# A change to a kernel

A Trainium2 kernel in Tile for eight cores. Each change is traced through the code before it is run; then its result is given, and at the end why.

## The inputs

From the reference program:

~~~python
kernel_name = 'mk_conv_seq_d2_conv_nchw512_r2_19dfc5'
~~~

The reference program's inputs, by name, type and shape, before any split over the cores:

~~~text
x: bfloat16 [16, 256, 32, 32]
L0_conv_gn_w: bfloat16 [256]
L0_conv_gn_b: bfloat16 [256]
L0_conv_qkv_w: bfloat16 [768, 256]
L0_conv_qkv_b: bfloat16 [768]
L0_conv_proj_w: bfloat16 [256, 256]
L0_conv_proj_b: bfloat16 [256]
L1_conv_router_w: bfloat16 [8, 256]
L1_conv_router_b: bfloat16 [8]
L1_conv_w1: bfloat16 [8, 64, 256, 1, 1]
L1_conv_w2: bfloat16 [8, 64, 64, 3, 3]
L1_conv_w3: bfloat16 [8, 256, 64, 1, 1]
L1_conv_g1: bfloat16 [64]
L1_conv_b1: bfloat16 [64]
L1_conv_m1: bfloat16 [64]
L1_conv_v1: bfloat16 [64]
L1_conv_g2: bfloat16 [64]
L1_conv_b2: bfloat16 [64]
L1_conv_m2: bfloat16 [64]
L1_conv_v2: bfloat16 [64]
L1_conv_g3: bfloat16 [256]
L1_conv_b3: bfloat16 [256]
L1_conv_m3: bfloat16 [256]
L1_conv_v3: bfloat16 [256]
~~~

## The kernel

This version passes the check below.

~~~python
import numpy as np
from concourse import mybir, bass
from concourse.libnrt import (PhysicalAddress, get_dma_mask_from_physical,
                              logical_to_physical_core_id)
DT = mybir.dt.bfloat16
F32 = mybir.dt.float32
ALU = mybir.AluOpType
ACT = mybir.ActivationFunctionType
ET = mybir.EngineType
def input_shard_spec():
    return {"x": (("core_a", "core_b", "hbm"), None, None, None)}
def phys_of(logical, node):
    return PhysicalAddress.from_phys(
        logical_to_physical_core_id(logical, node, trn_type="TRN2"), node_id=node)
class Kern:
    def __init__(self, tc, ins, outs):
        self.tc, self.nc, self.ins, self.out = tc, tc.nc, ins, outs[0]
    def evac(self, eng, out, in_, bias=None, relu=False, accum=None):
        nc = self.nc
        if eng == "a":
            func = ACT.Relu if relu else (ACT.Identity if bias is not None else ACT.Copy)
            kw = {}
            if bias is not None:
                kw["bias"] = bias
            if accum is not None:
                kw["accum_out"] = accum
            nc.scalar.activation(out, in_, func, **kw)
        else:
            if bias is None:
                nc.vector.tensor_copy(out, in_)
            elif relu:
                nc.vector.tensor_scalar(out, in_, bias, 0.0, ALU.add, ALU.max)
            elif accum is not None:
                nc.vector.tensor_scalar(out, in_, bias, None, ALU.add, ALU.add, accum_out=accum)
            else:
                nc.vector.tensor_scalar(out, in_, bias, None, ALU.add)
    def setup(self):
        nc, ins, cp, wp = self.nc, self.ins, self.const, self.work
        x = ins["x"]
        self.x = [cp.tile([128, 2, 1024], DT, name=f"x{i}") for i in range(2)]
        xq = [nc.sync, nc.scalar]
        for t in range(2):
            xq[t].dma_start(out=self.x[0][:, t], in_=x[0, t * 128:(t + 1) * 128].rearrange("p h w -> p (h w)"))
        eye = nc.inline_tensor(np.eye(128, dtype=np.float32), name="c_eye")
        d64 = (np.arange(128)[:, None] % 64 == np.arange(128)[None, :] % 64).astype(np.float32)
        bd = (np.arange(128)[:, None] // 8 == np.arange(128)[None, :] // 8).astype(np.float32) / 8.0
        d64t = nc.inline_tensor(d64, name="c_d64")
        bdt = nc.inline_tensor(bd, name="c_bd")
        self.ident = cp.tile([128, 128], DT, name="ident")
        self.d64 = cp.tile([128, 128], DT, name="d64")
        self.bd = cp.tile([128, 128], F32, name="bd")
        va = cp.tile([16, 128], DT, name="va")
        vb = cp.tile([64, 128], DT, name="vb")
        qw = cp.tile([128, 6, 256], DT, name="qw")
        warm = cp.tile([128, 512], DT, name="warm")
        nc.vector.memset(warm[:], 0.0)
        nc.gpsimd.dma_start(self.ident[:], eye[:])
        nc.sync.dma_start(out=qw[:], in_=ins["L0_conv_qkv_w"].rearrange("(k p) c -> p k c", p=128))
        nc.sync.dma_start(out=self.bd[:], in_=bdt[:])
        nc.sync.dma_start(out=va[0:2], in_=ins["L0_conv_gn_w"].rearrange("(k c) -> k c", c=128))
        nc.sync.dma_start(out=va[2:4], in_=ins["L0_conv_gn_b"].rearrange("(k c) -> k c", c=128))
        nc.sync.dma_start(out=va[4:10], in_=ins["L0_conv_qkv_b"].rearrange("(k c) -> k c", c=128))
        nc.sync.dma_start(out=va[10:12], in_=ins["L0_conv_proj_b"].rearrange("(k c) -> k c", c=128))
        nc.sync.dma_start(out=self.x[1][:], in_=x[1].rearrange("(t p) h w -> p t (h w)", p=128))
        nc.gpsimd.dma_start(self.d64[:], d64t[:])
        self.pw = pw = cp.tile([128, 2, 256], DT, name="pw")
        nc.sync.dma_start(out=pw[:], in_=ins["L0_conv_proj_w"].rearrange("(k p) c -> p k c", p=128))
        r = 0
        for n in ("g3", "b3", "m3", "v3"):
            nc.sync.dma_start(out=vb[r:r + 2], in_=ins["L1_conv_" + n].rearrange("(k c) -> k c", c=128))
            r += 2
        for n in ("g1", "b1", "m1", "v1", "g2", "b2", "m2", "v2"):
            for h in range(2):
                nc.sync.dma_start(out=vb[r:r + 1, h * 64:(h + 1) * 64], in_=ins["L1_conv_" + n].rearrange("(k c) -> k c", k=1))
            r += 1
        for t in range(2):
            nc.sync.dma_start(out=vb[r:r + 8], in_=ins["L1_conv_router_w"][:, t * 128:(t + 1) * 128])
            r += 8
        nvb = r
        rb = cp.tile([1, 8], DT, name="rb")
        nc.sync.dma_start(out=rb[:], in_=ins["L1_conv_router_b"].rearrange("(k c) -> k c", k=1))
        w1r = cp.tile([128, 4, 256], DT, name="w1r")
        w2r = cp.tile([128, 4, 576], DT, name="w2r")
        w3r = cp.tile([128, 8, 2, 64], DT, name="w3r")
        for t in range(2):
            nc.sync.dma_start(out=w3r[:, :, t], in_=ins["L1_conv_w3"][:, t * 128:(t + 1) * 128].rearrange("e p i a b -> p e (i a b)"))
        nc.sync.dma_start(out=w1r[:], in_=ins["L1_conv_w1"].rearrange("(k e) o i a b -> (e o) k (i a b)", e=2))
        nc.sync.dma_start(out=w2r[:], in_=ins["L1_conv_w2"].rearrange("(k e) o i a b -> (e o) k (i a b)", e=2))
        self.onesf = cp.tile([128, 128], F32, name="onesf")
        nc.gpsimd.memset(self.onesf[:], 1.0)
        self.onesb = cp.tile([128, 1], DT, name="onesb")
        nc.gpsimd.memset(self.onesb[:], 1.0)
        self.mhalf = cp.tile([128, 8], F32, name="mhalf")
        nc.gpsimd.memset(self.mhalf[:], -0.5)
        self.v = {i: wp.tile([128, 8, 4, 65], DT, name="v", bufs=2) for i in range(2)}
        for i in range(2):
            nc.gpsimd.memset(self.v[i][:, :, :, 64:65], 1.0)
        def warmup(n, rhs):
            ps = self.psM.tile([128, 512], F32, name="M", tag="M")
            for _ in range(n):
                nc.tensor.matmul(ps[:], warm[:, 0:128], rhs, start=True, stop=True)
        warmup(8, warm[:])
        x0 = self.x[0]
        mv = self.mv[0]
        junk = wp.tile([128, 1024], DT, name="junk")
        nc.scalar.activation(junk[:], x0[:, 1], ACT.Copy, scale=1.0 / 1024, accum_out=mv[:, 1, 0:1])
        nc.scalar.activation(junk[:], x0[:, 1], ACT.Square, scale=1.0 / 32, accum_out=mv[:, 1, 1:2])
        self.gn_stats(0, (0,))
        wT_ps = [self.psS.tile([128, 1024], DT, name="S", tag="S") for _ in range(2)]
        self.wT = [cp.tile([128, 768], DT, name=f"wT{t}") for t in range(2)]
        for t in range(2):
            for k in range(6):
                nc.tensor.transpose(wT_ps[t][:, k * 128:(k + 1) * 128], qw[:, k, t * 128:(t + 1) * 128], self.ident[:])
        g = self.gn_groups(0)
        self.evac("a", self.wT[0][:], wT_ps[0][:, 0:768])
        va_ps = self.psM.tile([128, 16], DT, name="M", tag="M")
        nc.tensor.transpose(va_ps[:, 0:12], va[0:12], self.ident[0:12, 0:12])
        warmup(6, warm[:])
        rstd = self.gn_rstd(g)
        self.vA = cp.tile([128, 12], F32, name="vA")
        self.evac("v", self.vA[:], va_ps[:, 0:12])
        self.evac("a", self.wT[1][:], wT_ps[1][:, 0:768])
        self.gn_apply(0, g, rstd)
        self.late = (pw, vb, nvb, rb, w1r, w2r, w3r)
    def late_small(self):
        nc, cp = self.nc, self.const
        pw, vb, nvb, rb, w1r, w2r, w3r = self.late
        vps = self.psM.tile([128, 64], DT, name="M", tag="M")
        nc.tensor.transpose(vps[:, 0:nvb], vb[0:nvb], self.ident[0:nvb, 0:nvb])
        vB = cp.tile([128, 64], F32, name="vB")
        self.evac("v", vB[:, 0:nvb], vps[:, 0:nvb])
        self.rwT = vB[:, 16:32].rearrange("p (k e) -> p k e", k=2)
        self.rwb = cp.tile([128, 2, 8], DT, name="rwb")
        nc.gpsimd.tensor_copy(self.rwb[:], self.rwT)
        gv = cp.tile([128, 4, 4], F32, name="gv")
        for i in range(4):
            nc.gpsimd.tensor_copy(gv[:, i, 0:2], vB[:, 2 * i:2 * i + 2])
            nc.gpsimd.tensor_copy(gv[:, i, 2:3], vB[:, 8 + i:9 + i])
            nc.gpsimd.tensor_copy(gv[:, i, 3:4], vB[:, 12 + i:13 + i])
        sc = cp.tile([128, 4], F32, name="bnsc")
        self.bnt = cp.tile([128, 4], F32, name="bnt")
        nc.gpsimd.tensor_scalar(sc[:], gv[:, 3], 1.0, 1e-5, ALU.mult, ALU.add)
        nc.gpsimd.tensor_tensor(sc[:], sc[:], self.mhalf[:, 0:4], ALU.pow)
        nc.gpsimd.tensor_mul(sc[:], sc[:], gv[:, 0])
        nc.gpsimd.tensor_mul(self.bnt[:], sc[:], gv[:, 2])
        nc.gpsimd.tensor_sub(self.bnt[:], gv[:, 1], self.bnt[:])
        w3s = cp.tile([128, 2, 8, 64], DT, name="w3s")
        self.w3s = w3s
        for t in range(2):
            nc.gpsimd.tensor_scalar(w3s[:, t], w3r[:, :, t], sc[:, t:t + 1], 1.0, ALU.mult, ALU.mult)
        self.w1 = cp.tile([128, 4, 256], DT, name="w1")
        self.w2 = cp.tile([128, 4, 9, 64], DT, name="w2")
        nc.gpsimd.tensor_scalar(self.w1[:], w1r[:], sc[:, 2:3], 1.0, ALU.mult, ALU.mult)
        for k in range(4):
            nc.gpsimd.tensor_scalar(self.w2[:, k], w2r[:, k].rearrange("p (i t) -> p t i", t=9), sc[:, 3:4], 1.0,
                                    ALU.mult, ALU.mult)
        self.h1 = [cp.tile([128, 34 * 34 + 8], DT, name=f"h1_{i}") for i in range(2)]
        for i in range(2):
            nc.gpsimd.memset(self.h1[i][:], 0.0)
    def late_pT(self):
        nc, cp, pw = self.nc, self.const, self.pw
        pps = self.psM.tile([128, 2, 256], DT, name="M", tag="M")
        self.pT = cp.tile([128, 2, 256], DT, name="pT")
        for t in range(2):
            for k in range(2):
                nc.tensor.transpose(pps[:, t, k * 128:(k + 1) * 128], pw[:, k, t * 128:(t + 1) * 128], self.ident[:])
        self.evac("v", self.pT[:], pps[:])
    def late_router(self):
        nc, cp = self.nc, self.const
        rb = self.late[3]
        ps = self.psM.tile([128, 2, 8], F32, name="M", tag="M")
        for ct in range(2):
            for k in range(2):
                nc.tensor.matmul(ps[:, ct], self.pw[:, k, ct * 128:(ct + 1) * 128], self.rwb[:, k], start=(k == 0), stop=(k == 1))
        self.MT = cp.tile([128, 2, 8], F32, name="MT")
        nc.vector.tensor_scalar(self.MT[:], ps[:], 1.0 / 1024, None, ALU.mult)
        self.B0 = cp.tile([128, 8], F32, name="B0")
        nc.gpsimd.memset(self.B0[:], 0.0)
        nc.gpsimd.tensor_copy(self.B0[0:1], rb[:])
        vb1k = cp.tile([128, 2], F32, name="vb1k")
        nc.gpsimd.tensor_scalar(vb1k[:], self.vA[:, 8:10], 1024.0, 0.0, ALU.mult, ALU.add)
        for hp in range(2):
            nc.vector.scalar_tensor_tensor(self.B0[:], self.MT[:, hp], vb1k[:, hp:hp + 1], self.B0[:], ALU.mult, ALU.add)
    def base(self, img):
        nc, wp = self.nc, self.work
        mp = wp.tile([128, 2], F32, name="mp", bufs=2)
        nc.vector.tensor_tensor(mp[:], self.mv[img][:, :, 0], self.vA[:, 10:12], ALU.add)
        b = self.B0
        for k in range(2):
            self.bases[img] = wp.tile([128, 8], F32, name=f"base{k}", bufs=2)
            nc.vector.scalar_tensor_tensor(self.bases[img][:], self.rwT[:, k], mp[:, k:k + 1], b[:], ALU.mult, ALU.add)
            b = self.bases[img]
        self.pr[img] = b
    def late_w3T(self, ks):
        nc = self.nc
        for k in ks:
            ps = self.psM.tile([128, 2, 128], DT, name="M", tag="M")
            for t in range(2):
                nc.tensor.transpose(ps[:, t], self.w3s[:, t, 2 * k:2 * k + 2], self.ident[:])
            self.evac("v", self.w3T[:, k].rearrange("p (t o) -> p t o", t=2), ps[:])
    def gn_stats(self, img, ts):
        nc, wp, x, mv = self.nc, self.work, self.x[img], self.mv[img]
        for t in ts:
            st = wp.tile([128, 2, 6], F32, name="gnst", bufs=2)
            ma = wp.tile([128, 2], F32, name="gnma", bufs=2)
            for c in range(2):
                nc.vector.bn_stats(st[:, c], x[:, t, c * 512:(c + 1) * 512])
            nc.vector.bn_aggr(ma[:], st[:])
            nc.vector.scalar_tensor_tensor(mv[:, t, 1:2], ma[:, 0:1], ma[:, 0:1], ma[:, 1:2], ALU.mult, ALU.add)
            nc.vector.tensor_copy(mv[:, t, 0:1], ma[:, 0:1])
    def gn_groups(self, img):
        gps = self.psM.tile([128, 2, 2], F32, name="M", tag="M")
        self.nc.tensor.matmul(gps[:], self.bd[:], self.mv[img][:], start=True, stop=True)
        return gps
    def gn_rstd(self, gps):
        nc, wp = self.nc, self.work
        g = wp.tile([128, 2, 2], F32, name="gng", bufs=2)
        nc.vector.tensor_copy(g[:], gps[:])
        m2 = wp.tile([128, 2], F32, name="gnm2", bufs=2)
        var = wp.tile([128, 2], F32, name="gnvar", bufs=2)
        nc.vector.tensor_tensor(m2[:], g[:, :, 0], g[:, :, 0], ALU.mult)
        nc.vector.scalar_tensor_tensor(var[:], g[:, :, 1], 1e-5, m2[:], ALU.add, ALU.subtract)
        nc.vector.tensor_scalar(var[:], var[:], 1e-5, None, ALU.max)
        nc.gpsimd.tensor_tensor(var[:], var[:], self.mhalf[:, 0:2], ALU.pow)
        return g, var
    def gn_apply(self, img, gps, rstd):
        nc, wp, x = self.nc, self.work, self.x[img]
        g, var = rstd
        scl = wp.tile([128, 2], F32, name="gnscl", bufs=2)
        sh = wp.tile([128, 2], F32, name="gnsh", bufs=2)
        nc.vector.tensor_mul(scl[:], var[:], self.vA[:, 0:2])
        nc.vector.scalar_tensor_tensor(sh[:], g[:, :, 0], -1.0, scl[:], ALU.mult, ALU.mult)
        nc.vector.tensor_add(sh[:], sh[:], self.vA[:, 2:4])
        self.xn[img] = xn = wp.tile([128, 2, 1024], DT, name="xn", bufs=2)
        for mh in range(2):
            for t in range(2):
                c = slice(mh * 512, mh * 512 + 512)
                nc.vector.tensor_scalar(xn[:, t, c], x[:, t, c], scl[:, t:t + 1], sh[:, t:t + 1], ALU.mult, ALU.add)
    def gn1(self):
        g = self.gn_groups(1)
        self.gn_apply(1, g, self.gn_rstd(g))
    def qk(self, img, oc, mh, eng="v"):
        nc, xn = self.nc, self.xn[img]
        dst = (self.q if oc < 2 else self.k)[img]
        ps = self.psM.tile([128, 512], F32, name="M", tag="M")
        for t in range(2):
            nc.tensor.matmul(ps[:], self.wT[t][:, oc * 128:(oc + 1) * 128], xn[:, t, mh * 512:(mh + 1) * 512],
                             start=(t == 0), stop=(t == 1))
        self.evac(eng, dst[:, oc % 2, mh * 512:(mh + 1) * 512], ps[:], bias=self.vA[:, 4 + oc:5 + oc])
    def vproj(self, img, j):
        nc, xn, v = self.nc, self.xn[img], self.v[img]
        ps = self.psM.tile([128, 2, 256], F32, name="M", tag="M")
        for i in range(2):
            for t in range(2):
                nc.tensor.matmul(ps[:, i], xn[:, t, (j + i) * 128:(j + i + 1) * 128], self.wT[t][:, 512:768],
                                 start=(t == 0), stop=(t == 1))
        self.evac("v", v[:, j:j + 2, :, 0:64], ps[:].rearrange("p j (h d) -> p j h d", h=4))
    def attn_S(self, img, hp, mh, j):
        nc = self.nc
        S = self.psS.tile([128, 2, 512], F32, name="S", tag="S")
        q, k = self.q[img], self.k[img]
        for h in range(2):
            r = slice(h * 64, h * 64 + 64)
            nc.tensor.matmul(S[:, h], k[r, hp, j * 128:(j + 1) * 128], q[r, hp, mh * 512:(mh + 1) * 512],
                             start=True, stop=True)
        P = self.pP.tile([128, 2, 512], DT, name="P")
        nc.scalar.activation(P[:], S[:], ACT.Exp, scale=0.125)
        return P
    def attn_AV(self, img, hp, mh, j, P):
        nc = self.nc
        if j == 0:
            self.av = self.psA.tile([128, 2, 512], F32, name="A", tag="A")
        v = self.v[img]
        for h in range(2):
            for mt in range(4):
                nc.tensor.matmul(self.av[:, h, mt * 65:mt * 65 + 65], P[:, h, mt * 128:(mt + 1) * 128],
                                 v[:, j, hp * 2 + h], start=(j == 0 and mt == 0), stop=(j == 7 and mt == 3))
    def attn_norm(self, img, hp, mh):
        nc, wp = self.nc, self.work
        rec = self.rec[img][:, mh * 2 + hp]
        av = self.av[:, :, 0:260].rearrange("p h (m d) -> p h m d", d=65)
        nc.vector.reciprocal(rec, av[:, :, :, 64:65])
        on = wp.tile([128, 4, 2, 64], DT, name="on", bufs=2)
        for h in range(2):
            nc.vector.tensor_tensor(on[:, :, h], av[:, h, :, 0:64], rec[:, h].to_broadcast([128, 4, 64]), ALU.mult)
        return on
    def attn_cs(self, img, hp, on):
        nc, wp = self.nc, self.work
        cs = self.psM.tile([128, 1], F32, name="M", tag="M")
        for mt in range(4):
            nc.tensor.matmul(cs[:], on[:, mt], self.onesb[:], start=(mt == 0), stop=(mt == 3))
        pr = wp.tile([128, 8], F32, name=f"pr{img}", bufs=4)
        nc.vector.scalar_tensor_tensor(pr[:], self.MT[:, hp], cs[:], self.pr[img][:], ALU.mult, ALU.add)
        self.pr[img] = pr
    def attn_tr(self, img, hp, mh, on, eng="v"):
        nc = self.nc
        tp = self.psM.tile([128, 512], DT, name="M", tag="M")
        for mt in range(4):
            nc.tensor.transpose(tp[:, mt * 128:(mt + 1) * 128], on[:, mt], self.ident[:])
        self.evac(eng, self.oT[img][:, hp, mh * 512:(mh + 1) * 512], tp[:], bias=self.vA[:, 8 + hp:9 + hp])
    def flag(self, img):
        nc, wp = self.nc, self.work
        rec = self.rec[img][:].rearrange("p u h m o -> p (u h m o)")
        low = wp.tile([128, 32], F32, name="glow")
        cnt = wp.tile([128, 1], F32, name="gcnt")
        good = wp.tile([128, 32], F32, name="ggood")
        nc.vector.tensor_scalar(low[:], rec, 1e25, None, ALU.is_le)
        nc.vector.scalar_tensor_tensor(good[:], rec, 1e-25, low[:], ALU.is_ge, ALU.mult, accum_out=cnt[:])
        ps = self.psM.tile([1, 1], F32, name="M", tag="M")
        nc.tensor.matmul(ps[:], cnt[:], self.onesf[:, 0:1], start=True, stop=True)
        n = wp.tile([1, 1], mybir.dt.int32, name="gn_ok", bufs=2)
        nc.vector.tensor_copy(n[:], ps[:])
        self.flags[img] = nc.values_load(n[0:1, 0:1], min_val=0, max_val=4096)
    def guard_rows(self, img, hp, mh, h, mt, on):
        nc, wp = self.nc, self.work
        q, k, v = self.q[img], self.k[img], self.v[img]
        r = slice(h * 64, h * 64 + 64)
        m = slice(mh * 512 + mt * 128, mh * 512 + mt * 128 + 128)
        mx = wp.tile([128, 3], F32, name="gmx")
        S = [self.psM.tile([128, 512], F32, name="M", tag="M") for _ in range(2)]
        for c in range(2):
            nc.tensor.matmul(S[c][:], q[r, hp, m], k[r, hp, c * 512:(c + 1) * 512], start=True, stop=True)
            nc.vector.tensor_reduce(mx[:, c:c + 1], S[c][:], mybir.AxisListType.X, ALU.max)
        nc.vector.tensor_tensor(mx[:, 2:3], mx[:, 0:1], mx[:, 1:2], ALU.max)
        nc.vector.tensor_scalar(mx[:, 2:3], mx[:, 2:3], -0.125, None, ALU.mult)
        P = wp.tile([128, 8, 128], DT, name="gP")
        for c in range(2):
            nc.scalar.activation(P[:, 4 * c:4 * c + 4], S[c][:].rearrange("p (j n) -> p j n", j=4), ACT.Exp,
                                 scale=0.125, bias=mx[:, 2:3])
        tp = self.psM.tile([128, 8, 128], DT, name="M", tag="M")
        for j in range(8):
            nc.tensor.transpose(tp[:, j], P[:, j], self.ident[:])
        PT = wp.tile([128, 8, 128], DT, name="gPT")
        nc.vector.tensor_copy(PT[:], tp[:])
        av = self.psM.tile([128, 65], F32, name="M", tag="M")
        for j in range(8):
            nc.tensor.matmul(av[:], PT[:, j], v[:, j, hp * 2 + h], start=(j == 0), stop=(j == 7))
        rec = wp.tile([128, 1], F32, name="grec")
        nc.vector.reciprocal(rec[:], av[:, 64:65])
        nc.vector.tensor_scalar(on[:, mt, h], av[:, 0:64], rec[:], None, ALU.mult)
    def guard(self, img):
        tc, wp = self.tc, self.work
        with tc.If(self.flags[img] < 4096, preferred_fallthrough_block=False):
            self.pr[img] = self.bases[img]
            for mh in range(2):
                for hp in range(2):
                    on = wp.tile([128, 4, 2, 64], DT, name="gon")
                    for h in range(2):
                        for mt in range(4):
                            self.guard_rows(img, hp, mh, h, mt, on)
                    self.attn_cs(img, hp, on)
                    self.attn_tr(img, hp, mh, on)
                for oc in range(2):
                    self.proj(img, mh, oc)
            for _ in self.conv(img):
                pass
    def proj(self, img, mh, oc):
        nc = self.nc
        oT, x, x1 = self.oT[img], self.x[img], self.x1[img]
        ps = self.psM.tile([128, 512], F32, name="M", tag="M")
        cols = slice(mh * 512, mh * 512 + 512)
        for t in range(2):
            nc.tensor.matmul(ps[:], self.pT[:, t, oc * 128:(oc + 1) * 128], oT[:, t, cols], start=(t == 0), stop=(t == 1))
        nc.vector.scalar_tensor_tensor(x1[:, oc, cols], ps[:], self.vA[:, 10 + oc:11 + oc], x[:, oc, cols], ALU.add, ALU.add)
    def router(self, img):
        nc, wp = self.nc, self.work
        lg = self.psM.tile([128, 4], F32, name="M", tag="M")
        pr = self.pr[img][:].rearrange("p (k e) -> p e k", e=2)
        for h in range(2):
            nc.tensor.matmul(lg[h * 64:h * 64 + 64], self.onesf[:, 0:64], pr[:, h], start=True, stop=True)
        rs = wp.tile([128, 4], F32, name="rs")
        nc.scalar.activation(rs[:], lg[:], ACT.Tanh, scale=0.5)
        nc.vector.tensor_scalar(rs[:], rs[:], 0.5, 0.5, ALU.mult, ALU.add)
        self.R = wp.tile([128, 4, 128], DT, name="R")
        for k in range(4):
            nc.vector.tensor_scalar(self.R[:, k], self.d64[:], rs[:, k:k + 1], None, ALU.mult)
    def mix1(self, eng="v"):
        nc = self.nc
        self.W1 = self.work.tile([128, 2, 128], DT, name="W1")
        ps = self.psM.tile([128, 2, 128], F32, name="M", tag="M")
        for t in range(2):
            for k in range(4):
                nc.tensor.matmul(ps[:, t], self.w1[:, k, t * 128:(t + 1) * 128], self.R[:, k], start=(k == 0), stop=(k == 3))
        self.evac(eng, self.W1[:], ps[:])
    def mix2(self):
        nc = self.nc
        self.W2 = self.work.tile([128, 6, 64], DT, name="W2")
        ps = self.psM.tile([128, 6, 64], F32, name="M", tag="M")
        for kh in range(3):
            for k in range(4):
                nc.tensor.matmul(ps[:, kh], self.w2[:, k, 3 * kh:3 * kh + 2], self.R[:, k, 0:64], start=(k == 0), stop=(k == 3))
        yield
        for kh in range(3):
            for k in range(4):
                nc.tensor.matmul(ps[0:64, 3 + kh], self.w2[:, k, 3 * kh + 2], self.R[:, k, 0:64], start=(k == 0), stop=(k == 3))
        self.evac("v", self.W2[:, 0:3], ps[:, 0:3])
        self.evac("v", self.W2[0:64, 3:6], ps[0:64, 3:6])
        yield
    def mix3(self, eng="v"):
        nc = self.nc
        self.W3 = self.work.tile([128, 256], DT, name="W3")
        ps = self.psM.tile([128, 256], F32, name="M", tag="M")
        for k in range(4):
            nc.tensor.matmul(ps[:], self.R[:, k], self.w3T[:, k], start=(k == 0), stop=(k == 3))
        self.evac(eng, self.W3[:], ps[:])
    def conv1(self, img, mh, tail):
        nc, x1 = self.nc, self.x1[img]
        h1v = self.h1v[img]
        ps = self.psM.tile([128, 512], F32, name="M", tag="M")
        for t in range(2):
            nc.tensor.matmul(ps[:], self.W1[:, t], x1[:, t, mh * 512:(mh + 1) * 512], start=(t == 0), stop=(t == 1))
        psv = ps[:].rearrange("p (r c) -> p r c", c=32)
        r0 = 1 + mh * 16
        self.evac("v", h1v[0:64, r0:r0 + 16, 1:33], psv[0:64], bias=self.bnt[0:64, 2:3], relu=True)
        self.evac("a" if tail else "v", h1v[64:128, r0:r0 + 16, 0:32], psv[64:128], bias=self.bnt[64:128, 2:3], relu=True)
    def conv2(self, img, tail):
        nc = self.nc
        h1v = self.h1v[img]
        ps = self.psM.tile([128, 512], F32, name="M", tag="M")
        for i in range(6):
            kh = i % 3
            for c in range(2):
                r0 = kh + 16 * c
                if i < 3:
                    lhsT, rhs = self.W2[:, kh], h1v[:, r0:r0 + 16, 0:32]
                else:
                    lhsT, rhs = self.W2[0:64, 3 + kh], h1v[0:64, r0:r0 + 16, 2:34]
                nc.tensor.matmul(ps[c * 64:c * 64 + 64], lhsT, rhs, start=(i == 0), stop=(i == 5))
            if i in (1, 3):
                yield
        self.h2 = h2 = self.work.tile([128, 512], DT, name="h2")
        if tail:
            for eng, c in (("a", slice(0, 256)), ("v", slice(256, 512))):
                self.evac(eng, h2[:, c], ps[:, c], bias=self.bnt[:, 3:4], relu=True)
        else:
            self.evac("v", h2[:], ps[:], bias=self.bnt[:, 3:4], relu=True)
        yield
    def conv3(self, img, oc):
        nc, x1, y = self.nc, self.x1[img], self.y[img]
        pss = [self.psM.tile([128, 512], F32, name="M", tag="M") for _ in range(2)]
        for c in range(2):
            r = slice(c * 64, c * 64 + 64)
            nc.tensor.matmul(pss[c][:], self.W3[r, oc * 128:(oc + 1) * 128], self.h2[r], start=True, stop=True)
        for c in range(2):
            cols = slice(c * 512, c * 512 + 512)
            nc.vector.scalar_tensor_tensor(y[:, oc, cols], pss[c][:], self.bnt[:, oc:oc + 1], x1[:, oc, cols], ALU.add, ALU.add)
        nc.vector.tensor_scalar(y[:, oc], y[:, oc], 0.0, None, ALU.max)
    def conv(self, img):
        self.h1v[img] = self.h1[img][:, 0:34 * 34].rearrange("p (r c) -> p r c", c=34)
        self.router(img)
        yield
        self.mix1()
        yield
        yield from self.mix2()
        self.mix3()
        yield
        for mh in range(2):
            self.conv1(img, mh, False)
            yield
        yield from self.conv2(img, False)
        for oc in range(2):
            self.conv3(img, oc)
            yield
    def tail(self):
        nc, wp, img = self.nc, self.work, 1
        self.h1v[img] = self.h1[img][:, 0:34 * 34].rearrange("p (r c) -> p r c", c=34)
        x, x1, y, oT = self.x[img], self.x1[img], self.y[img], self.oT[img]
        cols = slice(512, 1024)
        pp = self.psS.tile([128, 2, 512], F32, name="S", tag="S")
        for oc in range(2):
            nc.tensor.matmul(pp[:, oc], self.ident[:], x[:, oc, cols], start=True, stop=False)
            nc.tensor.matmul(pp[:, oc], self.pT[:, 0, oc * 128:(oc + 1) * 128], oT[:, 0, cols], start=False, stop=False)
        on = self.ons.pop()
        self.attn_cs(img, 1, on)
        self.attn_tr(img, 1, 1, on, "a")
        self.router(img)
        for oc in range(2):
            nc.tensor.matmul(pp[:, oc], self.pT[:, 1, oc * 128:(oc + 1) * 128], oT[:, 1, cols], start=False, stop=True)
            self.evac("av"[oc], x1[:, oc, cols], pp[:, oc], bias=self.vA[:, 10 + oc:11 + oc])
        self.mix1("v")
        self.conv1(img, 0, True)
        for _ in self.mix2():
            pass
        self.conv1(img, 1, True)
        self.mix3("a")
        pss = [self.psS.tile([128, 2, 512], F32, name="S", tag="S") for _ in range(2)]
        for oc in range(2):
            for c in range(2):
                nc.tensor.matmul(pss[oc][:, c], self.ident[:], x1[:, oc, c * 512:(c + 1) * 512], start=True, stop=False)
        for _ in self.conv2(img, True):
            pass
        self.flag(img)
        for oc in range(2):
            for c in range(2):
                r = slice(c * 64, c * 64 + 64)
                nc.tensor.matmul(pss[oc][:, c], self.W3[r, oc * 128:(oc + 1) * 128], self.h2[r], start=False, stop=True)
            for c in range(2):
                self.evac("av"[c], y[:, oc, c * 512:(c + 1) * 512], pss[oc][:, c], bias=self.bnt[:, oc:oc + 1], relu=True)
    ORDER = ((0, 0), (0, 1), (1, 0), (1, 1), (4, 0), (2, 0), (5, 0), (3, 0), (4, 1), (6, 0), (5, 1), (7, 0), (2, 1), (3, 1),
             (6, 1), (7, 1))
    def send(self, cc, img):
        nc, tc, out = self.nc, self.tc, self.out
        y, ev = self.y[img], self.every[img]
        for arm in tc.SwitchCoreId([ET.Pool, ET.SP]):
            me = arm.logical % 8
            base = arm.logical - me
            pa = [phys_of(base + s, arm.node_id_4) for s in range(8)]
            sem = lambda s, oc: cc.sems[1 + img * 14 + (s - 1) * 2 + oc]
            if me:
                mask = get_dma_mask_from_physical(arm.pa.phys, pa[0].phys)
                for oc in range(2):
                    cc.remote_dma(ev[oc][:, me - 1], y[:, oc], remote_sem=sem(me, oc), pid=pa[0].pnc,
                                  routing_id=pa[0].rid, dma_engine_mask=mask)
            else:
                for s, oc in self.ORDER:
                    src = y[:, oc]
                    if s:
                        n = bin(get_dma_mask_from_physical(pa[s].phys, pa[0].phys)).count("1")
                        src = ev[oc][:, s - 1]
                        cc.wait_inc(sem(s, oc), n, acquire=[src])
                    nc.sync.dma_start(out=out[2 * s + img, oc * 128:oc * 128 + 128].rearrange("p h w -> p (h w)"), in_=src)
    def run(self):
        tc, nc = self.tc, self.nc
        self.xn, self.q, self.k, self.h1v, self.pr, self.bases, self.flags = {}, {}, {}, {}, {}, {}, {}
        with (tc.sbuf_pool(name="const", bufs=1) as self.const,
              tc.sbuf_pool(name="work", bufs=1) as self.work,
              tc.sbuf_pool(name="pp", bufs=8) as self.pP,
              tc.psum_pool(name="psS", bufs=2) as self.psS,
              tc.psum_pool(name="psA", bufs=1) as self.psA,
              tc.psum_pool(name="psM", bufs=2) as self.psM):
            cp = self.const
            mk = lambda n, shape, dt=DT: [cp.tile(shape, dt, name=f"{n}{i}") for i in range(2)]
            self.oT, self.x1, self.y = mk("oT", [128, 2, 1024]), mk("x1_", [128, 2, 1024]), mk("y", [128, 2, 1024])
            self.q, self.k = mk("q", [128, 2, 1024]), mk("k", [128, 2, 1024])
            self.mv, self.rec = mk("mv", [128, 2, 2], F32), mk("rec", [128, 4, 2, 4, 1], F32)
            self.w3T = cp.tile([128, 4, 256], DT, name="w3T")
            self.every = [[cp.tile([128, 7, 1024], DT, name=f"ev{i}{o}") for o in range(2)] for i in range(2)]
            evs = [e[:] for pair in self.every for e in pair]
            with tc.manual_schedule(engines={ET.PE, ET.DVE, ET.Activation}):
                self.setup()
                self.qk(0, 0, 0, "v")
                self.qk(0, 2, 0, "a")
            with tc.collective(replica_groups=[list(range(8))], shared_outs=evs, sems=29) as cc:
                passed = cc.remote_sem_update_broadcast(cc.sems[0]).ins
                with tc.manual_schedule(engines={ET.PE, ET.DVE}):
                    self.attend(cc)
                    self.tail()
                self.guard(1)
                self.send(cc, 1)
                cc.wait_inc(cc.sems[0], passed.remote_sem_inc(), acquire=evs)
    def attend(self, cc):
        steps = [(i, hp, mh, j) for i in range(2) for mh in range(2) for hp in range(2) for j in range(8)]
        ons = self.ons = []
        cv = self.conv(0)
        nxt = lambda: next(cv, None)
        qk, vp = self.qk, self.vproj
        def tr(img, hp, mh):
            on = ons.pop(0)
            self.attn_cs(img, hp, on)
            self.attn_tr(img, hp, mh, on)
        def fin0():
            self.guard(0)
            self.send(cc, 0)
        fill = {
            0: [(qk, 0, 2, 1), (vp, 0, 0)],
            1: [(vp, 0, 2), (vp, 0, 4), (self.late_small,)],
            2: [(vp, 0, 6), (qk, 0, 1, 0)],
            3: [(qk, 0, 3, 0), (self.late_pT,)],
            4: [(qk, 0, 3, 1), (self.late_router,), (self.base, 0)],
            5: [(qk, 0, 0, 1)],
            6: [(tr, 0, 0, 0)],
            7: [(qk, 0, 1, 1), (self.gn_stats, 1, (0, 1))],
            8: [(self.late_w3T, (0, 1)), (self.base, 1)],
            9: [(self.late_w3T, (2, 3)), (self.gn1,)],
            10: [(tr, 0, 1, 0)],
            11: [(self.proj, 0, 0, 0)],
            12: [(self.proj, 0, 0, 1)],
            13: [(qk, 1, 0, 0)],
            14: [(tr, 0, 0, 1), (qk, 1, 2, 0)],
            15: [(qk, 1, 2, 1)],
            16: [(vp, 1, 0), (vp, 1, 2)],
            17: [(vp, 1, 4), (vp, 1, 6)],
            18: [(tr, 0, 1, 1), (qk, 1, 1, 0)],
            19: [(qk, 1, 3, 0), (self.proj, 0, 1, 0), (nxt,)],
            20: [(self.proj, 0, 1, 1), (nxt,)],
            21: [(qk, 1, 3, 1), (nxt,)],
            22: [(tr, 1, 0, 0), (nxt,), (self.flag, 0)],
            23: [(qk, 1, 0, 1), (nxt,)],
            24: [(nxt,), (nxt,)],
            25: [(nxt,)],
            26: [(tr, 1, 1, 0), (nxt,)],
            27: [(qk, 1, 1, 1), (nxt,), (nxt,)],
            28: [(nxt,), (self.proj, 1, 0, 0)],
            29: [(nxt,), (fin0,), (self.proj, 1, 0, 1)],
            30: [(tr, 1, 0, 1)],
        }
        pend = []
        def do_av():
            s, P = pend.pop(0)
            self.attn_AV(*s, P)
            if s[3] == 7:
                ons.append(self.attn_norm(*s[:3]))
        for p in range(32):
            n = 2 * p
            pend.append((steps[n], self.attn_S(*steps[n])))
            if p == 0:
                pend.append((steps[1], self.attn_S(*steps[1])))
            for _ in range(2 if p > 1 else 0):
                do_av()
            for f, *a in fill.get(p, ()):
                f(*a)
            if p:
                pend.append((steps[n + 1], self.attn_S(*steps[n + 1])))
        while pend:
            do_av()
def kernel(tc, ins, outs):
    Kern(tc, ins, outs).run()
~~~

## The check

Each version is built for the chip and then run in the instruction-level simulator with its race detector on. The run must end, and the outputs must be finite and agree with the reference within bounds. A version can fail by a data race, a semaphore race, a deadlock, NaN or inf, wrong values, a read of memory that it has not written, or a refusal by the build. The simulator fills memory that was never written with NaN and refuses most reads of bytes that still belong to an earlier tile. Tile gives a tile its slot at its first write; tiles of one tag take their slots in the order in which the code first writes them, while other ready work may be reordered; a deadlock over slots is found when the kernel is built.

## Change 1, to the kernel above

~~~diff
--- before.py
+++ after.py
@@ -99,7 +99,7 @@
             ps = self.psM.tile([128, 512], F32, name="M", tag="M")
             for _ in range(n):
                 nc.tensor.matmul(ps[:], warm[:, 0:128], rhs, start=True, stop=True)
-        warmup(8, warm[:])
+        warmup(11, warm[:])
         x0 = self.x[0]
         mv = self.mv[0]
         junk = wp.tile([128, 1024], DT, name="junk")
@@ -111,7 +111,8 @@
         for t in range(2):
             for k in range(6):
                 nc.tensor.transpose(wT_ps[t][:, k * 128:(k + 1) * 128], qw[:, k, t * 128:(t + 1) * 128], self.ident[:])
-        g = self.gn_groups(0)
+            if t == 0:
+                g = self.gn_groups(0)
         self.evac("a", self.wT[0][:], wT_ps[0][:, 0:768])
         va_ps = self.psM.tile([128, 16], DT, name="M", tag="M")
         nc.tensor.transpose(va_ps[:, 0:12], va[0:12], self.ident[0:12, 0:12])
@@ -198,13 +199,17 @@
             for t in range(2):
                 nc.tensor.transpose(ps[:, t], self.w3s[:, t, 2 * k:2 * k + 2], self.ident[:])
             self.evac("v", self.w3T[:, k].rearrange("p (t o) -> p t o", t=2), ps[:])
-    def gn_stats(self, img, ts):
+    def gn_stats(self, img, ts, cs=(0, 1)):
         nc, wp, x, mv = self.nc, self.work, self.x[img], self.mv[img]
         for t in ts:
-            st = wp.tile([128, 2, 6], F32, name="gnst", bufs=2)
+            if 0 in cs:
+                self.st = wp.tile([128, 2, 6], F32, name="gnst", bufs=2)
+            st = self.st
+            for c in cs:
+                nc.vector.bn_stats(st[:, c], x[:, t, c * 512:(c + 1) * 512])
+            if 1 not in cs:
+                continue
             ma = wp.tile([128, 2], F32, name="gnma", bufs=2)
-            for c in range(2):
-                nc.vector.bn_stats(st[:, c], x[:, t, c * 512:(c + 1) * 512])
             nc.vector.bn_aggr(ma[:], st[:])
             nc.vector.scalar_tensor_tensor(mv[:, t, 1:2], ma[:, 0:1], ma[:, 0:1], ma[:, 1:2], ALU.mult, ALU.add)
             nc.vector.tensor_copy(mv[:, t, 0:1], ma[:, 0:1])
@@ -220,8 +225,7 @@
         var = wp.tile([128, 2], F32, name="gnvar", bufs=2)
         nc.vector.tensor_tensor(m2[:], g[:, :, 0], g[:, :, 0], ALU.mult)
         nc.vector.scalar_tensor_tensor(var[:], g[:, :, 1], 1e-5, m2[:], ALU.add, ALU.subtract)
-        nc.vector.tensor_scalar(var[:], var[:], 1e-5, None, ALU.max)
-        nc.gpsimd.tensor_tensor(var[:], var[:], self.mhalf[:, 0:2], ALU.pow)
+        nc.gpsimd.tensor_scalar(var[:], var[:], 1e-5, -0.5, ALU.max, ALU.pow)
         return g, var
     def gn_apply(self, img, gps, rstd):
         nc, wp, x = self.nc, self.work, self.x[img]
@@ -284,20 +288,18 @@
         for h in range(2):
             nc.vector.tensor_tensor(on[:, :, h], av[:, h, :, 0:64], rec[:, h].to_broadcast([128, 4, 64]), ALU.mult)
         return on
-    def attn_cs(self, img, hp, on):
+    def attn_tr(self, img, hp, mh, on, eng="v"):
         nc, wp = self.nc, self.work
-        cs = self.psM.tile([128, 1], F32, name="M", tag="M")
+        ps = self.psM.tile([128, 512], F32, name="M", tag="M")
+        cs, tp = ps[:, 511:512], ps[:, 0:256].bitcast(DT)
         for mt in range(4):
-            nc.tensor.matmul(cs[:], on[:, mt], self.onesb[:], start=(mt == 0), stop=(mt == 3))
-        pr = wp.tile([128, 8], F32, name=f"pr{img}", bufs=4)
-        nc.vector.scalar_tensor_tensor(pr[:], self.MT[:, hp], cs[:], self.pr[img][:], ALU.mult, ALU.add)
-        self.pr[img] = pr
-    def attn_tr(self, img, hp, mh, on, eng="v"):
-        nc = self.nc
-        tp = self.psM.tile([128, 512], DT, name="M", tag="M")
+            nc.tensor.matmul(cs, on[:, mt], self.onesb[:], start=(mt == 0), stop=(mt == 3))
         for mt in range(4):
             nc.tensor.transpose(tp[:, mt * 128:(mt + 1) * 128], on[:, mt], self.ident[:])
-        self.evac(eng, self.oT[img][:, hp, mh * 512:(mh + 1) * 512], tp[:], bias=self.vA[:, 8 + hp:9 + hp])
+        pr = wp.tile([128, 8], F32, name=f"pr{img}", bufs=4)
+        nc.vector.scalar_tensor_tensor(pr[:], self.MT[:, hp], cs, self.pr[img][:], ALU.mult, ALU.add)
+        self.pr[img] = pr
+        self.evac(eng, self.oT[img][:, hp, mh * 512:(mh + 1) * 512], tp, bias=self.vA[:, 8 + hp:9 + hp])
     def flag(self, img):
         nc, wp = self.nc, self.work
         rec = self.rec[img][:].rearrange("p u h m o -> p (u h m o)")
@@ -310,7 +312,7 @@
         nc.tensor.matmul(ps[:], cnt[:], self.onesf[:, 0:1], start=True, stop=True)
         n = wp.tile([1, 1], mybir.dt.int32, name="gn_ok", bufs=2)
         nc.vector.tensor_copy(n[:], ps[:])
-        self.flags[img] = nc.values_load(n[0:1, 0:1], min_val=0, max_val=4096)
+        self.count[img] = n
     def guard_rows(self, img, hp, mh, h, mt, on):
         nc, wp = self.nc, self.work
         q, k, v = self.q[img], self.k[img], self.v[img]
@@ -340,7 +342,8 @@
         nc.vector.tensor_scalar(on[:, mt, h], av[:, 0:64], rec[:], None, ALU.mult)
     def guard(self, img):
         tc, wp = self.tc, self.work
-        with tc.If(self.flags[img] < 4096, preferred_fallthrough_block=False):
+        n = self.nc.values_load(self.count[img][0:1, 0:1], min_val=0, max_val=4096)
+        with tc.If(n < 4096, preferred_fallthrough_block=False):
             self.pr[img] = self.bases[img]
             for mh in range(2):
                 for hp in range(2):
@@ -348,7 +351,6 @@
                     for h in range(2):
                         for mt in range(4):
                             self.guard_rows(img, hp, mh, h, mt, on)
-                    self.attn_cs(img, hp, on)
                     self.attn_tr(img, hp, mh, on)
                 for oc in range(2):
                     self.proj(img, mh, oc)
@@ -385,16 +387,17 @@
     def mix2(self):
         nc = self.nc
         self.W2 = self.work.tile([128, 6, 64], DT, name="W2")
-        ps = self.psM.tile([128, 6, 64], F32, name="M", tag="M")
+        ps = self.psM.tile([128, 3, 64], F32, name="M", tag="M")
         for kh in range(3):
             for k in range(4):
                 nc.tensor.matmul(ps[:, kh], self.w2[:, k, 3 * kh:3 * kh + 2], self.R[:, k, 0:64], start=(k == 0), stop=(k == 3))
+        self.evac("v", self.W2[:, 0:3], ps[:])
         yield
+        ps = self.psM.tile([64, 3, 64], F32, name="M", tag="M")
         for kh in range(3):
             for k in range(4):
-                nc.tensor.matmul(ps[0:64, 3 + kh], self.w2[:, k, 3 * kh + 2], self.R[:, k, 0:64], start=(k == 0), stop=(k == 3))
-        self.evac("v", self.W2[:, 0:3], ps[:, 0:3])
-        self.evac("v", self.W2[0:64, 3:6], ps[0:64, 3:6])
+                nc.tensor.matmul(ps[:, kh], self.w2[:, k, 3 * kh + 2], self.R[:, k, 0:64], start=(k == 0), stop=(k == 3))
+        self.evac("v", self.W2[0:64, 3:6], ps[:])
         yield
     def mix3(self, eng="v"):
         nc = self.nc
@@ -471,7 +474,6 @@
             nc.tensor.matmul(pp[:, oc], self.ident[:], x[:, oc, cols], start=True, stop=False)
             nc.tensor.matmul(pp[:, oc], self.pT[:, 0, oc * 128:(oc + 1) * 128], oT[:, 0, cols], start=False, stop=False)
         on = self.ons.pop()
-        self.attn_cs(img, 1, on)
         self.attn_tr(img, 1, 1, on, "a")
         self.router(img)
         for oc in range(2):
@@ -521,7 +523,7 @@
                     nc.sync.dma_start(out=out[2 * s + img, oc * 128:oc * 128 + 128].rearrange("p h w -> p (h w)"), in_=src)
     def run(self):
         tc, nc = self.tc, self.nc
-        self.xn, self.q, self.k, self.h1v, self.pr, self.bases, self.flags = {}, {}, {}, {}, {}, {}, {}
+        self.xn, self.q, self.k, self.h1v, self.pr, self.bases, self.count = {}, {}, {}, {}, {}, {}, {}
         with (tc.sbuf_pool(name="const", bufs=1) as self.const,
               tc.sbuf_pool(name="work", bufs=1) as self.work,
               tc.sbuf_pool(name="pp", bufs=8) as self.pP,
@@ -555,24 +557,23 @@
         nxt = lambda: next(cv, None)
         qk, vp = self.qk, self.vproj
         def tr(img, hp, mh):
-            on = ons.pop(0)
-            self.attn_cs(img, hp, on)
-            self.attn_tr(img, hp, mh, on)
+            self.attn_tr(img, hp, mh, ons.pop(0))
         def fin0():
             self.guard(0)
             self.send(cc, 0)
+        st = self.gn_stats
         fill = {
             0: [(qk, 0, 2, 1), (vp, 0, 0)],
             1: [(vp, 0, 2), (vp, 0, 4), (self.late_small,)],
             2: [(vp, 0, 6), (qk, 0, 1, 0)],
             3: [(qk, 0, 3, 0), (self.late_pT,)],
-            4: [(qk, 0, 3, 1), (self.late_router,), (self.base, 0)],
-            5: [(qk, 0, 0, 1)],
-            6: [(tr, 0, 0, 0)],
-            7: [(qk, 0, 1, 1), (self.gn_stats, 1, (0, 1))],
-            8: [(self.late_w3T, (0, 1)), (self.base, 1)],
-            9: [(self.late_w3T, (2, 3)), (self.gn1,)],
-            10: [(tr, 0, 1, 0)],
+            4: [(qk, 0, 3, 1), (self.late_router,)],
+            5: [(qk, 0, 0, 1), (self.base, 0), (st, 1, (0,), (0,))],
+            6: [(tr, 0, 0, 0), (st, 1, (0,), (1,))],
+            7: [(qk, 0, 1, 1), (st, 1, (1,), (0,))],
+            8: [(self.late_w3T, (0, 1)), (st, 1, (1,), (1,))],
+            9: [(self.late_w3T, (2, 3)), (self.base, 1)],
+            10: [(tr, 0, 1, 0), (self.gn1,)],
             11: [(self.proj, 0, 0, 0)],
             12: [(self.proj, 0, 0, 1)],
             13: [(qk, 1, 0, 0)],
@@ -581,18 +582,18 @@
             16: [(vp, 1, 0), (vp, 1, 2)],
             17: [(vp, 1, 4), (vp, 1, 6)],
             18: [(tr, 0, 1, 1), (qk, 1, 1, 0)],
-            19: [(qk, 1, 3, 0), (self.proj, 0, 1, 0), (nxt,)],
+            19: [(self.proj, 0, 1, 0), (qk, 1, 3, 0), (nxt,)],
             20: [(self.proj, 0, 1, 1), (nxt,)],
             21: [(qk, 1, 3, 1), (nxt,)],
-            22: [(tr, 1, 0, 0), (nxt,), (self.flag, 0)],
+            22: [(tr, 1, 0, 0), (nxt,)],
             23: [(qk, 1, 0, 1), (nxt,)],
             24: [(nxt,), (nxt,)],
-            25: [(nxt,)],
+            25: [(nxt,), (self.flag, 0)],
             26: [(tr, 1, 1, 0), (nxt,)],
-            27: [(qk, 1, 1, 1), (nxt,), (nxt,)],
-            28: [(nxt,), (self.proj, 1, 0, 0)],
-            29: [(nxt,), (fin0,), (self.proj, 1, 0, 1)],
-            30: [(tr, 1, 0, 1)],
+            27: [(qk, 1, 1, 1), (nxt,)],
+            28: [(nxt,), (nxt,)],
+            29: [(fin0,), (self.proj, 1, 0, 0)],
+            30: [(tr, 1, 0, 1), (self.proj, 1, 0, 1)],
         }
         pend = []
         def do_av():
~~~

### Trace

1. Hunks in order.
 - `warmup(11, ...)`: three more matmuls into one psM tile.
 - `gn_groups(0)` moves between the two groups of six transposes (psM, `mv[0]`).
 - `gn_stats` gains `cs` and keeps `self.st` (tag gnst, 2 slots).
 - `gn_rstd`: one Pool `tensor_scalar` with max and pow replaces a DVE max and a Pool pow.
 - `attn_cs` merges into `attn_tr`: one psM bank holds `cs` at fp32 column 511 and `tp` in columns 0:256 seen as bf16.
 - `flag` stores the tile in `self.count`; `values_load` moves into `guard`.
 - `mix2` uses two psM tiles.
 - The fill table shifts `base`, stats, `gn1`, `flag`, `proj` and the `nxt` calls.

2. Setup. The psM tiles are still written in the order warmup, gps, va_ps, warmup. The third and fourth wait for releases: the first warmup has no reader, and gps is read by `tensor_copy(g[:], gps[:])`. Could that copy wait for the second warmup? It is on DVE and needs only the gps matmul, and the DVE work before it needs only inputs. The gps matmul reads `mv[0]`: t=0 comes from `gn_stats(0, (0,))`, t=1 from two `accum_out` activations, all traced earlier. The t=1 transposes wait behind it on PE, and no producer of `mv[0]` needs them. No cycle forms.

3. `gn_stats`. With the default `cs`, tile, two `bn_stats` and `bn_aggr` run as before. Split: trip 5 is t=0, c=0, which allocates and continues; trip 6 is t=0, c=1, which reuses `self.st`, aggregates and writes `mv[1][:,0]`. Trips 7 and 8 do t=1. No other `gn_stats` call falls between, so `bn_aggr` always reads both halves of the same tile. `base(1)` at 9 and `gn1` at 10 read `mv[1]` after trip 8. `xn[1]` is first read by `qk(1,0,0)` at 13.

4. `nc.gpsimd.tensor_scalar(var[:], var[:], 1e-5, -0.5, ALU.max, ALU.pow)`. The value is max(var, 1e-5) to the power -0.5, as before. Operands are SBUF fp32, so Pool's lack of PSUM access is not touched. Is pow legal as the second scalar op on Pool? The kernel already uses Pool `tensor_scalar` with two immediates, and Pool `pow` in `tensor_tensor`; the combination is new. The Trainium skill does not say which ALU ops that form takes. No printed line refuses it, so a residue of doubt stays. The var write by DVE, the Pool op and the DVE read are cross-engine edges on one tile, which Tile waits on. `mhalf` stays in use in `late_small`.

5. `attn_tr` bytes. The psM tile is 2 KiB per partition, one bank. `cs` is bytes 2044..2047; `tp` is `ps[:, 0:256].bitcast(DT)`, 512 bf16, bytes 0..1023. They are disjoint. Do the transposes damage `cs`? The four `cs` matmuls (start at mt=0, stop at mt=3) all precede the transposes on PE, and the Trainium skill's PSUM page states that matmuls complete in program order and that a clear affects bits, not data. The sum is finished, nothing accumulates onto it again, and its data survives. The transposes write 128 bf16 each, even and 4-byte aligned, so every element lands at its own address.

6. Readers of that bank. `pr` reads `cs` on DVE; `evac` reads `tp` on DVE, or on ScalarE in `tail` (`"a"`). The PSUM page names two reads by different engines in one bank and quadrant as a collision. Does anything order them? Both views belong to one tile, and Tile serializes same-bank pairs of different engines within a tensor. The existing tail of `conv2` relies on that too, with "a" and "v" reading different columns of one `ps`. The DVE read is traced after all transposes, so it is ordered against PE as well.

7. Names for `pr`. Trip 4 runs `late_router` (MT, B0), trip 5 `base(0)`, trip 6 the first `tr`, which reads `self.pr[0]`. `base(1)` at 9 precedes `tr(1, ...)` at 22. Inside `guard`, `self.pr[img] = self.bases[img]` stands before `attn_tr`. Each call still allocates one `pr{img}` from 4 slots.

8. `mix2`. The first tile takes 3x64 columns and is evacuated before the yield. The second is [64, 3, 64]: lhsT `w2[:, k, 3*kh+2]` has 64 columns, giving 64 output partitions, evacuated to `W2[0:64, 3:6]`. Each kh group finishes before the next one's start. Rows 64:128 of `W2[:, 3:6]` stay unwritten, but `conv2` reads `self.W2[0:64, 3 + kh]`.

9. `nxt` count. Segments: router 1, mix1 2, mix2 3 and 4, mix3 5, conv1 6 and 7, conv2 8, 9 and 10, conv3 11 and 12. Calls: 19 to 23 give five, 24 gives 6 and 7, 25 gives 8, 26 gives 9, 27 gives 10, 28 gives 11 and 12. `fin0` at 29 therefore finds both halves of `y[0]` written.

10. psM slots while conv2's `ps` is open, trips 25 to 27. It holds one slot. `flag(0)` then takes the other and is read by `tensor_copy`; `tr` at 26 takes it next, then `qk(1,1,1)`. Could strict rotation hand `tr` the held slot? Slots come from a free pool, and the previous table put cs and tp, two tiles, into the same window. Each tenant's DVE reader is traced before the next tenant's matmul. No cycle.

11. `flag`. At 25 all four `rec[0]` parts exist, since the last image-0 step, index 31, finished its AV by about trip 17. `count[0]` is read in `guard(0)` at 29; `count[1]` is set in `tail` before `guard(1)`. gn_ok has 2 slots, so both live. `self.flags` has no remaining reader.

12. Moved projections. `proj(1,0,*)` at 29 and 30 needs `oT[1]` columns 0:512, from `tr` at 22 and 26. `conv1(1, 0)` in `tail` reads `x1` later. `proj(0,1,0)` at 19 follows `tr(0,1,1)` at 18. `k[1]` from `qk(1,3,0)` at 19 is first needed by step 40 at trip 20.

13. No certain fault is met. The riskiest new access is the shared bank of `cs` and `tp`, closed by finishing the `cs` group before the first transpose and by the single tile that orders its readers. What is left is the builder's view of Pool max/pow and of `bitcast` on a PSUM slice; nothing printed counts against either. The forecast is a pass.

Verdict before the run: it passes the check (chance of passing: 83 in 100).

### Result

The version was refused by the build.

~~~text
AssertionError: tensor_scalar on nc.gpsimd: op0=max and op1=pow must each be one of bypass, add, subtract, mult, max, min, is_equal, is_gt, is_ge, is_le, is_lt, the Pool engine's TENSOR_SCALAR op set (neuron-cc: NCC_IXCG966 "Instruction engine check failed (Pool)"; a bit-vector op pair is a Vector-engine-only form there, NCC_IBIR766). not_equal and the bit-vector ops run on nc.vector.tensor_scalar; divide, pow, mod and abs_max on neither engine's tensor_scalar
~~~

## Trying a fix

Step 4 of the trace already raised this doubt: whether pow may be the second scalar op on Pool. The message settles it: "op0=max and op1=pow" in `gn_rstd`'s `nc.gpsimd.tensor_scalar` falls outside Pool's TENSOR_SCALAR set, and VectorE's form refuses pow too. The Pool `tensor_tensor` pow with `mhalf` must return.

~~~diff
--- before.py
+++ after.py
@@ -226,5 +226,6 @@
         nc.vector.tensor_tensor(m2[:], g[:, :, 0], g[:, :, 0], ALU.mult)
         nc.vector.scalar_tensor_tensor(var[:], g[:, :, 1], 1e-5, m2[:], ALU.add, ALU.subtract)
-        nc.gpsimd.tensor_scalar(var[:], var[:], 1e-5, -0.5, ALU.max, ALU.pow)
+        nc.gpsimd.tensor_scalar(var[:], var[:], 1e-5, 1.0, ALU.max, ALU.mult)
+        nc.gpsimd.tensor_tensor(var[:], var[:], self.mhalf[:, 0:2], ALU.pow)
         return g, var
     def gn_apply(self, img, gps, rstd):
~~~

Max and mult both stand in the message's Pool set, and multiplying by 1.0 keeps the value; the pow is the `tensor_tensor` form that the first kernel built with. Both Pool instructions access the tile `var`, so Tile makes the second wait for the first, and `mhalf` is already filled. The clamp stays on Pool as the change wanted. The remaining risk is a fault that the refusal hid, chiefly the bitcast bank shared by `cs` and `tp`, or slot order around the moved `flag` and `mix2` tiles. Chance of passing: 80 in 100.

The patched version passed the check.

The run confirms that Pool's `tensor_scalar` takes max with mult and that no other fault in the change stops the check; no hunk was tested alone, and the patched version was not run on a chip. The patch cures the fault for the check. It keeps the clamp on Pool and gives up the fusion into one instruction, with a multiplication by 1.0 as filler.

## Why change 1 failed

The rule comes from the message: each of the two ops of a Pool `tensor_scalar` has to belong to that instruction's own op set, whatever `tensor_tensor` accepts on the same engine. Before the change, `gn_rstd` kept to it by clamping on VectorE with a single op and taking the power in a Pool `tensor_tensor`, its exponent read from `mhalf`.

On a chip. The build refuses this version, so no program exists and nothing reaches a chip.

The trace in hindsight. Step 4 asked the right question, "Is pow legal as the second scalar op on Pool?", then left it at "No printed line refuses it, so a residue of doubt stays". The absence of a refusal decided nothing, and pow in `tensor_tensor` was weighed as support for pow in `tensor_scalar`.

The printed code gave a hint. The kernel before the change fills a [128, 8] tile `mhalf` with -0.5 and reads it in `late_small` and `gn_rstd`, each time through `tensor_tensor`. Its Pool `tensor_scalar` calls use only mult and add, even where 1.0 or 0.0 is a dummy second operand. In `late_small` a mult and add by immediates is followed by a separate pow with the tile. That shape suggests that an immediate pow was not available; it does not prove it. The op set itself is in the message, not in the code.

Step 13 named the shared bank of `cs` and `tp` as the riskiest new access; the patched version keeps that bank and passes. The doubt that the same step left open over Pool max and pow was the one that counted, and the forecast of a pass carried it forward at too little weight. Its clause "nothing printed counts against either" is too strong for Pool max and pow, since the hint above stood in the printed code.

To carry over. When a change writes a `tensor_scalar` with a new op or a new pair of ops, as a fusion of two instructions does, check op0 and op1 against that instruction's own op set on that engine; an op that works in `tensor_tensor` there, as pow does on Pool, need not be allowed.
